# A change to a kernel

A Trainium2 kernel in raw Bass. Each change is traced through the code before it is run; then its result is given, and at the end why.

## The inputs

From the reference program:

~~~python
kernel_name = 'mk_lm_tower_d1_tok_ids768_r4_19dda6'
~~~

The reference program's inputs, by name, type and shape:

~~~text
x: int32 [8, 256]
L0_tok_embed_table: float32 [12565, 64]
L0_tok_proj_up: float32 [192, 64]
L0_attn_Wq: float32 [192, 192]
L0_attn_bq: float32 [192]
L0_attn_Wk: float32 [192, 192]
L0_attn_bk: float32 [192]
L0_attn_Wv: float32 [192, 192]
L0_attn_bv: float32 [192]
L0_ffn_Wg: float32 [192, 4]
L0_ffn_bg: float32 [4]
L0_ffn_We: float32 [4, 192, 4]
L0_ffn_be: float32 [4, 4]
L0_ffn_W1: float32 [4, 4, 192, 768]
L0_ffn_b1: float32 [4, 4, 768]
L0_ffn_W2: float32 [4, 4, 768, 192]
L0_ffn_b2: float32 [4, 4, 192]
L0_ffn_Wp: float32 [192, 192]
L0_ffn_bp: float32 [192]
L0_ffn_gamma: float32 [192]
L0_ffn_beta: float32 [192]
~~~

## The kernel

This version passes the check below. Parts that the changes do not touch are left out, as marked.

~~~python
from contextlib import ExitStack
import numpy as np
import concourse.bass as bass
from concourse import mybir
F32 = mybir.dt.float32
F16 = mybir.dt.float16
BF16 = mybir.dt.bfloat16
I32 = mybir.dt.int32
U32 = mybir.dt.uint32
ALU = mybir.AluOpType
ACT = mybir.ActivationFunctionType
AX = mybir.AxisListType
P = 128
EPS = 1e-5
def at_least(eng, sem, count):
    if isinstance(count, int) and count <= 0:
        return
    eng.wait_ge(sem, count)
def lm_tower(nc, x, table, proj, Wq, bq, Wk, bk, Wv, bv, Wg, bg, We, be, W1, b1, W2, b2, Wp, bp, gamma, beta, out):
    B, S = x.shape
    VOCAB, RANK = table.shape
    D = proj.shape[0]
    G, E = We.shape[0], We.shape[2]
    H = W1.shape[3]
    NT = B * S // P
    TOKENS = NT * P
    CB = S // P
    DR = D - P
    D1 = D + 1
    R1 = RANK + 1
    DL = D + 4 * (1 + G)
    EX = G * E
    K = 2
    HC = H // P
    C = 1 + G
    SLOTS = 4
    ROUNDS = -(-(K * TOKENS // P + EX - 1) // SLOTS)
    ST = ROUNDS * SLOTS
    STP = ST + 2 * SLOTS
    GROUP = 8
    LOAD1, LOAD2 = 64, 16
    BUSY = 9
    LATE = 3
    EARLY = (B - LATE) * CB
    FULL = K * TOKENS // P // SLOTS
    AHEAD = (FULL + 1) * SLOTS - 1
    assert (CB, RANK, K) == (2, 64, 2) and HC * P == H and S == CB * P
    ROW = D + DR
    HB = HC // 2
    x_rows = nc.dram_tensor("x_rows", [TOKENS, ROW], F32).ap()
    y_rows = nc.dram_tensor("y_rows", [K * TOKENS + SLOTS * P, D], F32).ap()
    with ExitStack() as ctx:
        def sb(name, shape, dt=F32):
            return ctx.enter_context(nc.sbuf_tensor(name, shape, dt))
        def sem(name):
            return ctx.enter_context(nc.semaphore(name))
        diff = sb("diff", [P, P])
        ident = sb("ident", [P, P])
        before = sb("before", [P, P], BF16)
        ones = sb("ones", [P, P], BF16)
        lane = sb("lane", [P, P], F16)
        rank4 = sb("rank4", [P, G])
        step_i = sb("step_i", [P, 3], I32)
        step_f = sb("step_f", [P, 2])
        later = sb("later", [P, SLOTS - 1])
        fill = sb("fill", [P, SLOTS - 1])
        carry = sb("carry", [P, EX, NT])
        row_id = sb("row_id", [P, K, NT])
        dump = sb("dump", [P, ROUNDS, SLOTS])
        ids = sb("ids", [P, NT], I32)
# ... lines 71 to 73 left out
        PT = sb("PT", [P, CB, DL])
# ... lines 75 to 106 left out
        ve = sb("ve", [P, 3 + LATE, CB])
        sd = sb("sd", [P, 3 + LATE, CB])
        rs = sb("rs", [P, 3 + LATE, CB])
        tn = sb("tn", [P, 3 + LATE, CB])
        lg = sb("lg", [P, NT * C, 4])
        runs_known, steps_known, pos_step = (sem(n) for n in ("runs_known", "steps_known", "pos_step"))
        rows_done = sem("rows_done")
        hot_own, hot_row = sem("hot_own"), sem("hot_row")
        experts_counted, experts_mm, tokens_known = (sem(n) for n in (
            "experts_counted", "experts_mm", "tokens_known"))
        lx = sb("lx", [P, NT * C, 4])
        r4 = sb("r4", [P, NT * C])
        pr = sb("pr", [P, NT, C, 4])
        pmax = sb("pmax", [P, NT, C])
        first = sb("first", [P, NT, C, 4])
        pr_v, first_v = (a[:, :, :, :].rearrange("p i c e -> p (i c) e") for a in (pr, first))
        pmax_v = pmax[:, :, :].rearrange("p i c -> p (i c)")
        key = sb("key", [P, NT * C, 4])
        kmax = sb("kmax", [P, NT * C])
        pg2 = sb("pg2", [P, NT, G])
        second = sb("second", [P, NT, G])
        gmax2 = sb("gmax2", [P, NT])
        sel = sb("sel", [P, K, NT, EX])
        both = sb("both", [P, NT, EX], BF16)
        wg_ = sb("wg_", [P, NT, G])
        wk = sb("wk", [P, K, NT])
        upto = sb("upto", [P, EX, NT])
        count_i = sb("count_i", [P, 2, EX], I32)
        tiles_e = sb("tiles_e", [P, EX])
        end_e = sb("end_e", [P, EX])
        unit = sb("unit", [P, EX])
        base_e = sb("base_e", [P, EX])
        run_i = sb("run_i", [P, 2, SLOTS - 1], I32)
        run = sb("run", [P, SLOTS - 1])
        run_end = sb("run_end", [P, SLOTS - 1])
        run_step = sb("run_step", [P, SLOTS - 1])
        skipped = sb("skipped", [P, SLOTS - 1])
        tile_of = sb("tile_of", [P, 1])
        beyond = sb("beyond", [P, SLOTS - 1, K * NT])
        moved = sb("moved", [P, K * NT])
        slot_h = sb("slot_h", [P, K * NT], F16)
        step_h = sb("step_h", [P, K * NT], F16)
        rows_h = sb("rows_h", [P, K * NT], F16)
        past = sb("past", [P, EX])
        expert_f = sb("expert_f", [P, 1])
        expert = sb("expert", [1, STP], I32)
        tiles_used = sb("tiles_used", [1, 1], I32)
        steps_loaded = sb("steps_loaded", [1, 1], I32)
        place = sb("place", [P, NT, EX])
        placed = sb("placed", [P, K, NT, EX])
        slot_f = sb("slot_f", [P, K * NT])
        slot_i = sb("slot_i", [P, K * NT], I32)
        slot_t = sb("slot_t", [P, 2, K * NT], I32)
        slot_p = sb("slot_p", [P, 2, K * NT])
        inv = sb("inv", [P, 4, ST])
        token_of = sb("token_of", [P, STP], I32)
        dest_of = sb("dest_of", [P, ST], I32)
        mixw = sb("mixw", [P, NT, D + EX + 1])
        wsel = sb("wsel", [P, NT, EX])
        token_i = [sb(f"token_i{u}", [P, 1], I32) for u in range(SLOTS)]
# ... lines 167 to 175 left out
        ys = sb("ys", [P, K, NT, D])
        room = ys[:, 0, :, :].rearrange("p i d -> p (i d)").bitcast(F16)
        hot_lane = room[:, 0:K * NT * P].rearrange("p (m l) -> p m l", l=P)
        hot_tile = room[:, K * NT * P:K * NT * (P + ST)].rearrange("p (m t) -> p m t", t=ST)
        stats_w = sb("stats_w", [P, 2, 8])
        ss3, ve3, sd3_s, rs3, tn3 = (sb(n, [P, NT]) for n in ("ss3", "ve3", "sd3_s", "rs3", "tn3"))
# ... lines 182 to 186 left out
        pA = [ctx.enter_context(nc.psum_tensor(f"pA{u}", [P, 1024], F32)) for u in range(2)]
        pX = [ctx.enter_context(nc.psum_tensor(f"pX{u}", [P, 512], F32)) for u in range(2)]
        pY = [ctx.enter_context(nc.psum_tensor(f"pY{u}", [P, 512], F32)) for u in range(2)]
        def units(v, j):
            return pA[v][:, 512 * (j // HB) + j % HB * P:512 * (j // HB) + (j % HB + 1) * P]
# ... lines 192 to 213 left out
        def ps_y(i):
            banks = [pY[0], pY[1], pA[0][:, 0:512], pA[0][:, 512:1024], pA[1][:, 0:512], pA[1][:, 512:1024]]
            return banks[i // 2 % 6][:, i % 2 * D:(i % 2 + 1) * D]
        GROUPS = [(0, 4), (4, 8), (8, 12), (12, 14), (14, 16)]
        ROOT_AT = {hi + 4: (g, lo, hi) for g, (lo, hi) in enumerate(GROUPS)}
# ... lines 219 to 222 left out
        consts, idle_set, warm_set = sem("consts"), sem("idle_set"), sem("warm_set")
        dve_done = sem("dve_done")
# ... lines 225 to 242 left out
        lg_ready, lg_exp = sem("lg_ready"), sem("lg_exp")
        picked, counted = sem("picked"), sem("counted")
        hot, inv_mm, routed, pool_done, slots_known, ends_known, experts_known, proj_twice = (sem(n) for n in (
            "hot", "inv_mm", "routed", "pool_done", "slots_known", "ends_known", "experts_known", "proj_twice"))
# ... lines 247 to 265 left out
        STEPS = B + 3
        def stage(s, off):
            return 0 <= s - off < B
        def norms(s):
            return slice(0, 2 if stage(s, 3) else 1) if s < B else slice(3, 3 + LATE)
        def tiles_in_use(eng):
            eng.wait_ge(experts_known, 1)
            return eng.value_load(tiles_used[0:1, 0:1], min_val=FULL * SLOTS, max_val=ST)
        block = ctx.enter_context(nc.Block())
        @block.sync
        def _(sp):
# ... lines 277 to 298 left out
            for b in range(B):
                sp.wait_ge(x2_done, b + 1)
                rows = slice(CB * b, CB * b + CB)
                sp.dma_start(x_store[:, rows, 0:D], x2[:, rows, :]).then_inc(x2_out, 16)
                sp.dma_start(x_store[:, rows, D:ROW], x2[:, rows, P:D]).then_inc(x2_out, 16)
            sp.wait_ge(b2p_ev, 1)
            sp.dma_start(Wp_r[DR:DR + EX, :], b2p[:, :]).then_inc(b2p_in, 16)
            sp.wait_ge(experts_known, 1)
            sp.wait_ge(runs_known, 1)
            def load(t, u):
                e = sp.value_load(expert[0:1, bass.ds(t, 1)], min_val=0, max_val=EX - 1)
                sp.dma_start(W1_m[u][:, :], W1_e[bass.ds(e, 1), 0:P, :].rearrange("a d h -> (a d) h")).then_inc(w1_in[u], 16)
                for n in range(2):
                    sp.dma_start(W1_r[u][n * DR:(n + 1) * DR, :],
                                 W1_e[bass.ds(e, 1), P:D, n * H // 2:(n + 1) * H // 2].rearrange("a d h -> (a d) h")).then_inc(w1_in[u], 16)
                with nc.allow_non_contiguous_dma(reason="one expert's bias in columns"):
                    sp.dma_start(b1_s[u][:, :], b1_e[bass.ds(e, 1), :].rearrange("a (j p) -> p (a j)", p=P)).then_inc(w1_in[u], 16)
                sp.dma_start(W2_s[u][:, :, :], W2_e[bass.ds(e, 1)].rearrange("a p j d -> (a p) j d")).then_inc(w2_in[u], 16)
# ... lines 317 to 320 left out
            def renew(t, v):
                new = sp.value_load(expert[0:1, bass.ds(t, 1)], min_val=0, max_val=EX - 1)
                old = sp.value_load(expert[0:1, bass.ds(t - SLOTS, 1)], min_val=0, max_val=EX - 1)
                with sp.If(new != old):
                    load(t, v)
                with sp.Else():
                    sp.sem_inc(w1_in[v], LOAD1)
                    sp.sem_inc(w2_in[v], LOAD2)
            def body(t, u):
                sp.wait_ge(down_mm, t)
                renew(t + SLOTS - 1, (u + SLOTS - 1) % SLOTS)
# ... lines 332 to 357 left out
        def _(pool):
            iota = dict(allow_small_or_imprecise_dtypes=True)
            pool.iota(diff[:, :], [[1, P]], base=0, channel_multiplier=-1, **iota).then_inc(consts, 1)
            pool.iota(step_i[:, 0:1], [[0, 1]], base=0, channel_multiplier=1).then_inc(consts, 1)
            pool.wait_ge(ids_in, 16)
            for i in range(NT):
                pool.indirect_dma_start(emb[:, i, :], None, table, bass.IndirectOffsetOnAxis(
                    ap=ids[:, i:i + 1].bitcast(U32), axis=0)).then_inc(gathered[i // CB], 16)
            pool.iota(lane[:, :], [[1, P]], base=0, channel_multiplier=0, **iota).then_inc(consts, 1)
            pool.iota(rank4[:, :], [[-1, G]], base=G, channel_multiplier=0, **iota).then_inc(consts, 1)
            pool.iota(fill[:, :], [[-1, SLOTS - 1]], base=SLOTS - 1, channel_multiplier=0, **iota).then_inc(consts, 1)
            pool.iota(row_id[:, 0, :], [[1, NT]], base=1, channel_multiplier=NT, **iota).then_inc(consts, 1)
            pool.iota(row_id[:, 1, :], [[-1, NT]], base=-1, channel_multiplier=-NT, **iota).then_inc(consts, 1)
            pool.iota(dump[:, :, :], [[0, ROUNDS], [P, SLOTS]], base=K * TOKENS, channel_multiplier=1, **iota).then_inc(consts, 1)
            pool.memset(token_of[:, ST:STP], 0).then_inc(consts, 1)
            for i in range(NT):
                if i % CB == 0:
                    pool.wait_ge(norm2, i // CB + 1)
                ins = pool.tensor_scalar(x2[:, i, 0:D], h2[:, i, :], mu2[:, i:i + 1], rs2[:, i:i + 1], ALU.subtract, ALU.mult)
                if i % CB == CB - 1:
                    ins.then_inc(x2_done, 1)
            pool.wait_ge(ends_known, 1)
            pool.wait_ge(masks, 3)
            pool.wait_ge(runs_known, 1)
            steps = [0]
            def linked(ins):
                steps[0] += 1
                ins.then_inc(pool_done, 1)
                pool.wait_ge(pool_done, steps[0])
            linked(pool.tensor_tensor(skipped[:, :], later[:, :], run[:, :], ALU.mult))
            into = step_f[:, 0:1]
            for k in range(SLOTS - 1):
                linked(pool.tensor_tensor(tile_of[:, :], into, skipped[:, k:k + 1], ALU.add))
                into = tile_of[:, :]
            linked(pool.tensor_tensor(past[:, :], tile_of[:, :].to_broadcast([P, EX]), end_e[:, :], ALU.subtract))
            linked(pool.tensor_scalar(past[:, :], past[:, :], 0.0, None, ALU.is_ge))
            width = EX // 2
            while width:
                into = past[:, 0:width] if width > 1 else expert_f[:, :]
                linked(pool.tensor_tensor(into, past[:, 0:width], past[:, width:2 * width], ALU.add))
                width //= 2
            pool.tensor_scalar(expert_f[:, :], expert_f[:, :], float(EX - 1), None, ALU.min).then_inc(experts_counted, 1)
            pool.tensor_copy(rows_h[:, :], row_id[:, :, :].rearrange("p k i -> p (k i)")).then_inc(rows_done, 1)
            pool.wait_ge(rows_done, 1)
            for q in range(K * NT // GROUP):
                ms = slice(q * GROUP, (q + 1) * GROUP)
                pool.wait_ge(hot_own, q + 1)
                pool.tensor_tensor(hot_tile[:, ms, :], hot_tile[:, ms, :],
                                   rows_h[:, ms].unsqueeze(2).to_broadcast([P, GROUP, ST]), ALU.mult).then_inc(hot_row, 1)
            pool.wait_ge(tokens_known, 1)
            pool.wait_ge(x2_out, 32 * B)
            def gather(t, u):
                pool.tensor_copy(token_i[u][:, :], token_of[:, bass.ds(t, 1)]).then_inc(token_copied, 1)
                pool.wait_ge(token_copied, t + 1)
                pool.sem_inc(pool_passed, 1)
                pool.indirect_dma_start(xg[u][:, :], None, x_rows, bass.IndirectOffsetOnAxis(
                    ap=token_i[u][:, :].bitcast(U32), axis=0)).then_inc(tok_in[u], 16)
            for t in range(SLOTS):
                gather(t, t)
            pool.wait_ge(tail_in, 48)
            pool.wait_ge(x2_done, B)
            pool.tensor_tensor(h2[:, :, :], h2[:, :, :], bet[:, :].unsqueeze(1).to_broadcast([P, NT, D]),
                               ALU.add).then_inc(resid, 1)
            pool.wait_ge(xs_mm, 1)
            gather(SLOTS, 0)
            pool.wait_ge(routed, 1)
            def body(t, u, i):
                at_least(pool, sent[u], 16 * i)
                pool.tensor_copy(dest_i[u][:, :], dest_of[:, bass.ds(t, 1)]).then_inc(dest_copied, 1)
                pool.wait_ge(dest_copied, t + 1)
                pool.wait_ge(y_ev, t + 1)
                pool.sem_inc(pool_passed, 1)
                pool.indirect_dma_start(y_rows, bass.IndirectOffsetOnAxis(
                    ap=dest_i[u][:, :].bitcast(U32), axis=0), yo[u][:, :], None).then_inc(sent[u], 16)
                pool.wait_ge(xs_mm, t + 2)
                gather(t + SLOTS + 1, (u + 1) % SLOTS)
# ... lines 434 to 448 left out
        def _(act):
            def copy(dst, src, s=None):
                ins = nc.scalar.activation(dst, src, ACT.Copy)
                if s is not None:
                    ins.then_inc(s, 1)
            loads = [0]
            def load_table(function):
                loads[0] += 1
                nc.scalar.activation(idle[:, loads[0]:loads[0] + 1], idle[:, 0:1], function)
            def exponentials(lo, hi):
                act.wait_ge(lg_ready, 1 if lo == 0 else 2)
                nc.scalar.activation(lg[:, C * lo:C * hi, :], lx[:, C * lo:C * hi, :], ACT.Exp).then_inc(lg_exp, 1)
            act.wait_ge(projT_mm, 1)
            act.wait_ge(zeros, 1)
# ... lines 463 to 469 left out
            def low_turned(b):
                act.wait_ge(low_mm, b + 1)
                copy(lowT[:, b, :], ps_low, low_ev)
            def roots(s, count):
                act.wait_ge(var12, count)
                nc.scalar.activation(sd[:, norms(s), :], ve[:, norms(s), :], ACT.Sqrt).then_inc(sd12, 1)
            low_turned(0)
            for s in range(STEPS):
# ... lines 478 to 508 left out
                if s == 1:
# ... lines 510 to 513 left out
                    act.wait_ge(M1_mm, 1)
                    nc.scalar.activation(M1T[0:R1, :], ps_m1, ACT.Copy, scale=float(D) ** -0.5).then_inc(M1_ev, 1)
                    act.wait_ge(gates_mm, 1)
                    copy(M2[0:R1, D:DL], ps_M2g, M2_ev)
                    for c in range(CB):
                        rows = slice(c * RANK, (c + 1) * RANK)
                        copy(PT[rows, c, D:DL], ps_PTg[rows, :], PT_done)
                if s == B:
                    load_table(ACT.Exp)
# ... lines 523 to 528 left out
            copy(b2T_r[:, :], ps_2r, b2T_ev)
            exponentials(EARLY, NT)
            load_table(ACT.Gelu)
            act.wait_ge(b2p_mm, 1)
            copy(b2p[:, :], ps_2p, b2p_ev)
            act.wait_ge(experts_mm, 1)
            copy(expert[:, :], ps_experts)
            copy(tiles_used[:, :], end_e[0:1, EX - 1:EX], experts_known)
            def body(t, u, loads):
                v = u % 2
                act.wait_ge(up_mm, t + 1)
                at_least(act, down_mm, t - 1)
                act.wait_ge(w1_in[u], loads)
                for j in range(HC):
                    ins = nc.scalar.activation(hT[v][:, j * P:(j + 1) * P], units(v, j), ACT.Gelu, bias=b1_s[u][:, j:j + 1])
                ins.then_inc(gelu_done, 1)
            for u in range(SLOTS):
                body(u, u, LOAD1)
            with act.Fori(1, FULL) as i:
                for u in range(SLOTS):
                    body(i * SLOTS + u, u, LOAD1 * (i + 1))
            used = tiles_in_use(act)
            with act.Fori(FULL, ROUNDS) as i:
                for u in range(SLOTS):
                    with act.If(used > i * SLOTS + u):
                        body(i * SLOTS + u, u, LOAD1 * (i + 1))
            load_table(ACT.Sqrt)
            def scaled(i):
                act.wait_ge(ys_in[i // CB], 16)
                nc.scalar.activation(ys[:, 0, i, :], ys[:, 0, i, :], ACT.Copy, scale=wk[:, 0, i:i + 1]).then_inc(y1w, 1)
            def turned_mix(j):
                act.wait_ge(mixT_mm, j + 1)
                at_least(act, proj_mm, j - 1)
                copy(mixT_m[:, j % 2, :], pX[j % 2][:, 0:P])
                copy(mixT_r[:, j % 2, :], pX[j % 2][0:DR + EX + 1, P:2 * P], mixT_ev)
            def square(i):
                act.wait_ge(proj_mm, i // 2 * 2 + 2)
                nc.scalar.activation(ys[:, 1, i, :], ps_y(i), ACT.Square, accum_out=ss3[:, i:i + 1]).then_inc(squared, 1)
            for i in range(NT + 5):
                if i in ROOT_AT:
                    g, lo, hi = ROOT_AT[i]
                    act.wait_ge(var3, g + 1)
                    nc.scalar.activation(sd3_s[:, lo:hi], ve3[:, lo:hi], ACT.Sqrt).then_inc(sd3, 1)
                if i < NT:
                    scaled(i)
# ... lines 574 to 578 left out
        def _(dve):
            made = [0]
            def link(ins):
                made[0] += 1
                ins.then_inc(dve_done, 1)
                dve.wait_ge(dve_done, made[0])
# ... lines 585 to 595 left out
            nc.vector.memset(carry[:, :, 0:1], 0.0)
            dve.wait_ge(consts, 1)
            nc.vector.tensor_scalar(ident[:, :], diff[:, :], 0.0, None, ALU.is_equal).then_inc(masks, 1)
            dve.wait_ge(proj_in, 16)
            nc.vector.tensor_copy(proj_s[:, :, 1, :], proj_s[:, :, 0, :]).then_inc(proj_twice, 1)
            nc.vector.tensor_scalar(before[:, :], diff[:, :], 0.0, -1.0, ALU.is_gt, ALU.add).then_inc(masks, 1)
            dve.wait_ge(consts, 2)
            nc.vector.tensor_scalar(step_i[:, 1:2], step_i[:, 0:1], 2, None, ALU.arith_shift_right)
            link(nc.vector.tensor_scalar(step_i[:, 2:3], step_i[:, 0:1], SLOTS - 1, None, ALU.bitwise_and))
# ... lines 605 to 611 left out
            for c in range(CB):
                rows = slice(c * RANK, (c + 1) * RANK)
                ins = nc.vector.tensor_scalar(PcT[rows, c, :], projT[rows, :], pmean[rows, 6:7], None, ALU.subtract)
            ins.then_inc(PcT_done, 1)
            dve.wait_ge(mean_mm, 1)
            nc.vector.tensor_tensor(Pc[:, :, :], proj_s[:, :, 0, :], ps_mean.unsqueeze(1).to_broadcast([D // 2, 2, RANK]),
                                    ALU.subtract).then_inc(Pc_done, 1)
            dve.wait_ge(vkq_in, 112)
            nc.vector.tensor_copy(vkqc[:, :, :, RANK:R1], vkq[:, :, :, D:D1]).then_inc(kq_bias, 1)
            def root_input(n, ready):
                nc.vector.tensor_scalar(ve[:, n, :], mv[:, n, :, 1], EPS, 0.25, ALU.add, ALU.mult).then_inc(ready, 1)
            def newton(n):
                link(nc.vector.tensor_tensor(tn[:, n, :], rs[:, n, :], ve[:, n, :], ALU.mult))
                return nc.vector.tensor_tensor(tn[:, n, :], tn[:, n, :], sd[:, n, :], ALU.add)
            def inverse_root(n, root, count):
                dve.wait_ge(root, count)
                link(nc.vector.reciprocal(rs[:, n, :], sd[:, n, :]))
                link(newton(n))
                link(nc.vector.reciprocal(rs[:, n, :], tn[:, n, :]))
            V = nc.vector
            def exponents(lo, hi, n):
                rows = slice(C * lo, C * hi)
                N = C * (hi - lo)
                lg_v = lg[:, rows, :].rearrange("p (i c) e -> p i (c e)", c=C)
                link(V.tensor_tensor(lg_v, raw[:, lo:hi, :], rs2[:, lo:hi].unsqueeze(2).to_broadcast([P, hi - lo, 4 * C]), ALU.mult))
                link(V.tensor_tensor(lg_v, lg_v, gate_b[:, :, :].rearrange("p c e -> p (c e)").unsqueeze(1).to_broadcast(
                    [P, hi - lo, 4 * C]), ALU.add))
                link(V.tensor_reduce(r4[:, rows], lg[:, rows, :], AX.X, ALU.max))
                V.tensor_tensor(lx[:, rows, :], lg[:, rows, :], r4[:, rows].unsqueeze(2).to_broadcast([P, N, 4]),
                                ALU.subtract).then_inc(lg_ready, 1)
            def probabilities(lo, hi, n):
                rows = slice(C * lo, C * hi)
                N = C * (hi - lo)
                dve.wait_ge(lg_exp, n)
                link(V.tensor_reduce(r4[:, rows], lg[:, rows, :], AX.X, ALU.add))
                link(V.reciprocal(r4[:, rows], r4[:, rows]))
                link(V.tensor_tensor(pr_v[:, rows, :], lg[:, rows, :], r4[:, rows].unsqueeze(2).to_broadcast([P, N, 4]),
                                     ALU.mult))
            def top(chosen, best, prob, n, keys, kbest):
                link(V.tensor_reduce(best, prob, AX.X, ALU.max))
                link(V.tensor_tensor(chosen, prob, best.unsqueeze(2).to_broadcast([P, n, 4]), ALU.is_equal))
                link(V.tensor_tensor(keys, chosen, rank4[:, :].unsqueeze(1).to_broadcast([P, n, 4]), ALU.mult))
                link(V.tensor_reduce(kbest, keys, AX.X, ALU.max))
                return V.tensor_tensor(chosen, keys, kbest.unsqueeze(2).to_broadcast([P, n, 4]), ALU.is_equal)
            def pick(lo, hi):
                rows, tiles, n = slice(C * lo, C * hi), slice(lo, hi), hi - lo
                link(top(first_v[:, rows, :], pmax_v[:, rows], pr_v[:, rows, :], C * n, key[:, rows, :], kmax[:, rows]))
                link(V.scalar_tensor_tensor(out=pg2[:, tiles, :], in0=first[:, tiles, 0, :], scalar=-4.0,
                                            in1=pr[:, tiles, 0, :], op0=ALU.mult, op1=ALU.add))
                link(top(second[:, tiles, :], gmax2[:, tiles], pg2[:, tiles, :], n, key[:, 0:n, :], kmax[:, 0:n]))
                for k, group in enumerate((first[:, tiles, 0, :], second[:, tiles, :])):
                    ins = V.tensor_tensor(sel[:, k, tiles, :].rearrange("p i (g e) -> p i g e", g=G),
                                          group.unsqueeze(3).to_broadcast([P, n, G, E]), first[:, tiles, 1:C, :], ALU.mult)
                link(ins)
                return V.tensor_tensor(both[:, tiles, :], sel[:, 0, tiles, :], sel[:, 1, tiles, :], ALU.add)
            for s in range(STEPS):
                if stage(s, 3):
# ... lines 669 to 672 left out
                if stage(s, 0):
# ... lines 674 to 677 left out
                    dve.wait_ge(h_read, s + 1)
                else:
                    link(ins)
                if s >= B:
                    for c in range(CB):
                        ins = V.bn_aggr(mv[:, 3 + s - B, c, :], stats[:, 1, c, :])
                    link(ins)
                    if s == B:
                        dve.wait_ge(gate_b_in, 32)
                        dve.wait_ge(consts, 9)
                        exponents(0, EARLY, 1)
                        probabilities(0, EARLY, 1)
                        link(pick(0, EARLY))
                    continue
                ns = norms(s)
                for n in range(ns.start, ns.stop):
                    for c in range(CB):
                        ins = V.bn_aggr(mv[:, n, c, :], stats[:, n, c, :])
# ... lines 696 to 700 left out
                for c in range(CB):
                    ins = V.tensor_scalar(lh[:, b % 2, c, 0:RANK], emb[:, CB * b + c, :], rs[:, 0, c:c + 1], None, ALU.mult)
                ins.then_inc(l_done, 1)
                if stage(s, 3):
                    tiles = slice(CB * (s - 3), CB * (s - 2))
                    V.tensor_copy(mu2[:, tiles], mv[:, 1, :, 0])
                    link(V.tensor_copy(rs2[:, tiles], rs[:, 1, :]))
                    dve.sem_inc(norm2, 1)
                if s == 0:
                    dve.wait_ge(gmean_mm, 1)
                    V.tensor_tensor(gates_c[:, :, :], gates[:, :, :, :].rearrange("p a c e -> p a (c e)"),
                                    ps_gmean.unsqueeze(1).to_broadcast([D // 2, 2, 4 * C]), ALU.subtract).then_inc(gates_done, 1)
            ns = norms(B + 2)
            root_input(ns, var12)
            inverse_root(ns, sd12, B + 1)
            V.tensor_copy(mu2[:, EARLY:NT].rearrange("p (b c) -> p b c", c=CB), mv[:, ns, :, 0])
            link(V.tensor_copy(rs2[:, EARLY:NT].rearrange("p (b c) -> p b c", c=CB), rs[:, ns, :]))
            dve.sem_inc(norm2, LATE)
            exponents(EARLY, NT, 2)
            probabilities(EARLY, NT, 2)
            pick(EARLY, NT).then_inc(picked, 1)
            dve.wait_ge(counted, 1)
            link(V.tensor_tensor_scan(upto[:, :, :].rearrange("p e i -> p (e i)"),
                                      carry[:, :, :].rearrange("p e i -> p (e i)"),
                                      ps_tot.rearrange("p e i -> p (e i)"), 0.0, ALU.mult, ALU.add))
            link(V.tensor_scalar(count_i[:, 0, :], upto[:, :, NT - 1], float(P - 1), None, ALU.add))
            link(V.tensor_scalar(count_i[:, 1, :], count_i[:, 0, :], 7, None, ALU.arith_shift_right))
            link(V.tensor_copy(tiles_e[:, :], count_i[:, 1, :]))
            link(V.tensor_tensor_scan(end_e[:, :], unit[:, :], tiles_e[:, :], 0.0, ALU.mult, ALU.add))
            link(V.tensor_tensor(base_e[:, :], end_e[:, :], tiles_e[:, :], ALU.subtract))
            V.tensor_scalar(base_e[:, :], base_e[:, :], float(P), None, ALU.mult).then_inc(ends_known, 1)
            dve.wait_ge(ends_known, 1)
            V.tensor_tensor(run_i[:, 0, :], end_e[:, EX - 1:EX].to_broadcast([P, SLOTS - 1]), fill[:, :], ALU.add)
            link(V.tensor_tensor(upto[:, :, :], upto[:, :, :], base_e[:, :].unsqueeze(2).to_broadcast([P, EX, NT]), ALU.add))
            V.tensor_scalar(run_i[:, 1, :], run_i[:, 0, :], 2, None, ALU.arith_shift_right)
            link(V.tensor_tensor(place[:, :, :], ps_rank, upto[:, :, :].rearrange("p e i -> p i e"), ALU.add))
            V.tensor_scalar(steps_loaded[:, :], end_e[0:1, EX - 1:EX], float(AHEAD), None, ALU.max)
            V.tensor_copy(run[:, :], run_i[:, 1, :]).then_inc(runs_known, 1)
            link(V.tensor_tensor(placed[:, :, :, :], sel[:, :, :, :],
                                 place[:, :, :].unsqueeze(1).to_broadcast([P, K, NT, EX]), ALU.mult))
            V.tensor_tensor_scan(run_end[:, :], unit[:, 0:SLOTS - 1], run[:, :], 0.0, ALU.mult, ALU.add)
            V.tensor_scalar(run_step[:, :], run[:, :], -float(SLOTS), 1.0, ALU.mult, ALU.add)
            link(V.tensor_reduce(slot_f[:, :], placed[:, :, :, :].rearrange("p k i e -> p (k i) e"), AX.X, ALU.add))
            link(V.tensor_copy(slot_i[:, :], slot_f[:, :]))
            V.tensor_scalar(slot_t[:, 0, :], slot_i[:, :], 7, None, ALU.arith_shift_right)
            link(V.tensor_scalar(slot_t[:, 1, :], slot_i[:, :], P - 1, None, ALU.bitwise_and))
            V.tensor_copy(slot_p[:, :, :], slot_t[:, :, :]).then_inc(slots_known, 1)
            dve.wait_ge(slots_known, 1)
            pairs = [P, SLOTS - 1, K * NT]
            def one_hots(hots, numbers, lo, hi):
                shape = [P, hi - lo, hots.shape[2]]
                return V.tensor_tensor(hots[:, lo:hi, :], lane[:, 0:shape[2]].unsqueeze(1).to_broadcast(shape),
                                       numbers[:, lo:hi].unsqueeze(2).to_broadcast(shape), ALU.is_equal)
            def hot_lanes(lo, hi):
                one_hots(hot_lane, slot_h, lo, hi).then_inc(hot, hi - lo)
            V.tensor_copy(slot_h[:, :], slot_p[:, 1, :])
            link(V.tensor_tensor(beyond[:, :, :], slot_p[:, 0, :].unsqueeze(1).to_broadcast(pairs),
                                 run_end[:, :].unsqueeze(2).to_broadcast(pairs), ALU.is_ge))
            V.tensor_tensor(beyond[:, :, :], beyond[:, :, :], run_step[:, :].unsqueeze(2).to_broadcast(pairs),
                            ALU.mult).then_inc(pos_step, 1)
            hot_lanes(0, GROUP)
            dve.wait_ge(pos_step, 1)
            V.tensor_reduce(moved[:, :], beyond[:, :, :].rearrange("p k m -> p m k"), AX.X, ALU.add).then_inc(pos_step, 1)
            dve.wait_ge(pos_step, 2)
            V.scalar_tensor_tensor(out=step_h[:, :], in0=slot_p[:, 0, :], scalar=float(SLOTS), in1=moved[:, :],
                                   op0=ALU.mult, op1=ALU.add).then_inc(steps_known, 1)
            dve.wait_ge(steps_known, 1)
            one_hots(hot_tile, step_h, 0, GROUP).then_inc(hot_own, 1)
            for lo in range(GROUP, K * NT, GROUP):
                one_hots(hot_tile, step_h, lo, lo + GROUP).then_inc(hot_own, 1)
                if lo == GROUP:
                    hot_lanes(lo, lo + GROUP)
            for lo in range(2 * GROUP, K * NT, GROUP // 2):
                hot_lanes(lo, lo + GROUP // 2)
            dve.wait_ge(inv_mm, 1)
            V.tensor_scalar(inv[:, 0, :], ps_inv, 0.0, float(TOKENS), ALU.is_lt, ALU.mult)
            link(V.tensor_scalar(inv[:, 1, :], ps_inv, -1.0, None, ALU.mult))
            link(V.tensor_tensor(inv[:, 1, :], inv[:, 1, :], ps_inv, ALU.max))
            V.tensor_scalar(token_of[:, 0:ST], inv[:, 1, :], -1.0, 0.0, ALU.add, ALU.max).then_inc(tokens_known, 1)
            V.tensor_scalar(inv[:, 2, :], inv[:, 1, :], 0.5, None, ALU.is_gt)
            link(V.tensor_tensor(inv[:, 3, :], inv[:, 1, :], inv[:, 0, :], ALU.add))
            spare = dump[:, :, :].rearrange("p a b -> p (a b)")
            link(V.scalar_tensor_tensor(out=inv[:, 3, :], in0=inv[:, 3, :], scalar=-1.0, in1=spare,
                                        op0=ALU.add, op1=ALU.subtract))
            link(V.tensor_tensor(inv[:, 3, :], inv[:, 3, :], inv[:, 2, :], ALU.mult))
            V.tensor_tensor(dest_of[:, :], inv[:, 3, :], spare, ALU.add).then_inc(routed, 1)
            for k, (group, gw) in enumerate(((first[:, :, 0, :], pmax[:, :, 0]), (second[:, :, :], gmax2[:, :]))):
                link(V.tensor_tensor(wg_[:, :, :], group, pmax[:, :, 1:C], ALU.mult))
                link(V.tensor_reduce(wk[:, k, :], wg_[:, :, :], AX.X, ALU.add))
                link(V.tensor_tensor(wk[:, k, :], wk[:, k, :], gw, ALU.mult))
            for k in range(K):
                V.tensor_tensor(placed[:, k, :, :], sel[:, k, :, :],
                                wk[:, k, :].unsqueeze(2).to_broadcast([P, NT, EX]), ALU.mult)
            link(V.tensor_copy(wsel[:, :, :], sel[:, 0, :, :]))
            link(V.tensor_tensor(mixw[:, :, D:D + EX], placed[:, 0, :, :], placed[:, 1, :, :], ALU.add))
            def turned(t, v):
                dve.wait_ge(xs_mm, t + 1)
                at_least(dve, up_mm, t - 1)
                V.tensor_copy(xs[v][:, :], pX[v][:, 0:2 * P]).then_inc(xs_ev, 1)
            turned(0, 0)
            turned(1, 1)
            def body(t, u, i):
                v = u % 2
                turned(t + 2, v)
                dve.wait_ge(down_mm, t + 1)
                at_least(dve, sent[u], 16 * i)
                V.tensor_copy(yo[u][:, :], pY[v][:, 0:D]).then_inc(y_ev, 1)
            for u in range(SLOTS):
                body(u, u, 0)
            dve.wait_ge(b2p_in, 16)
            weights = ((0, Wp_m[:, :], slice(0, P)), (1, Wp_r[:, :], slice(0, DR + EX + 1)))
            for n, w, rows in weights:
                ins = V.bn_stats(stats_w[rows, n, 0:6], w)
            link(ins)
            for n, w, rows in weights:
# ... lines 816 to 829 left out
            def mix(i):
                dve.wait_ge(y1w, i + 1)
                V.scalar_tensor_tensor(out=mixw[:, i, 0:D], in0=ys[:, 1, i, :], scalar=wk[:, 1, i:i + 1],
                                       in1=ys[:, 0, i, :], op0=ALU.mult, op1=ALU.add).then_inc(mix_done, 1)
            def scaled_down(i):
                dve.wait_ge(proj_mm, i + 1)
                V.scalar_tensor_tensor(out=fin[:, i, :], in0=ps_y(i), scalar=rs3[:, i:i + 1], in1=gam[:, :],
                                       op0=ALU.mult, op1=ALU.mult).then_inc(z_done, 1)
                if i % CB == CB - 1:
                    tiles = slice(i + 1 - CB, i + 1)
                    dve.wait_ge(z_done, i + 1)
                    V.tensor_tensor(fin[:, tiles, :], fin[:, tiles, :], h2[:, tiles, :], ALU.add).then_inc(fin_done, 1)
            pending = []
            for i in range(NT + 5):
                if i in ROOT_AT:
                    g, lo, hi = ROOT_AT[i]
                    dve.wait_ge(squared, hi)
                    V.tensor_scalar(ve3[:, lo:hi], ss3[:, lo:hi], 0.25 / D, 0.25 * EPS, ALU.mult, ALU.add).then_inc(var3, 1)
                if i < NT:
                    mix(i)
# ... lines 850 to 862 left out
        def _(pe):
            def two(out_ap, m_l, m_r, r_l, r_r):
                pe.matmul(out_ap, m_l, r_l, start=True, stop=False)
                return pe.matmul(out_ap, m_r, r_r, start=False, stop=True)
            def fill_idle(count, tile):
                for _ in range(count):
                    pe.matmul(pX[0][:, 0:P], tile, tile, start=True, stop=True)
# ... lines 870 to 896 left out
            def halves(out_ap, lhsT, rhs):
                for c in range(2):
                    mm = pe.matmul(out_ap, lhsT(c), rhs(c), start=(c == 0), stop=(c == 1))
                return mm
# ... lines 901 to 916 left out
            def low_turn(b):
                pe.wait_ge(gathered[b], 16 * CB)
                at_least(pe, low_ev, b)
                pe.transpose(ps_low, emb[:, CB * b:CB * b + CB, :].rearrange("p c r -> p (c r)"),
                             ident[:, :]).then_inc(low_mm, 1)
# ... lines 922 to 988 left out
            for m in range(K * NT):
                pe.wait_ge(hot, (m // (GROUP // 2) + 1) * (GROUP // 2) if m >= 2 * GROUP else (m // GROUP + 1) * GROUP)
                pe.wait_ge(hot_row, m // GROUP + 1)
                mm = pe.matmul(ps_inv, hot_lane[:, m, :], hot_tile[:, m, :], start=(m == 0), stop=(m == K * NT - 1))
            mm.then_inc(inv_mm, 1)
            def keep_busy(scratch):
                for _ in range(BUSY):
                    pe.matmul(scratch, ident[:, :], ident[:, :], start=True, stop=True)
            keep_busy(pA[1][:, 0:P])
            def turn(t, u, loads):
                v = u % 2
                pe.wait_ge(tok_in[u], loads)
                at_least(pe, xs_ev, t - 1)
                pe.transpose(pX[v][:, 0:P], xg[u][:, 0:P], ident[:, :])
                pe.transpose(pX[v][:, P:2 * P], xg[u][:, P:ROW], ident[:, :]).then_inc(xs_mm, 1)
# ... lines 1004 to 1017 left out
            def down(t, u, loads):
                v = u % 2
                pe.wait_ge(w2_in[u], loads)
                pe.wait_ge(gelu_done, t + 1)
                at_least(pe, y_ev, t - 1)
                for j in range(HC):
                    mm = pe.matmul(pY[v][:, 0:D], hT[v][:, j * P:(j + 1) * P], W2_s[u][:, j, :],
                                   start=(j == 0), stop=(j == HC - 1))
                mm.then_inc(down_mm, 1)
# ... lines 1027 to 1029 left out
            def next_up(t, u, i):
                up(t + 1, (u + 1) % SLOTS, LOAD1 * (i + (2 if u == SLOTS - 1 else 1)))
            def next_turn(t, u, i):
                turn(t + 2, (u + 2) % SLOTS, 16 * (i + (2 if u >= SLOTS - 2 else 1)))
            def body(t, u, i):
                next_turn(t, u, i)
                next_up(t, u, i)
                down(t, u, LOAD2 * (i + 1))
# ... lines 1038 to 1065 left out
_INS = ["x", "L0_tok_embed_table", "L0_tok_proj_up", "L0_attn_Wq", "L0_attn_bq", "L0_attn_Wk", "L0_attn_bk", "L0_attn_Wv",
        "L0_attn_bv", "L0_ffn_Wg", "L0_ffn_bg", "L0_ffn_We", "L0_ffn_be", "L0_ffn_W1", "L0_ffn_b1", "L0_ffn_W2",
        "L0_ffn_b2", "L0_ffn_Wp", "L0_ffn_bp", "L0_ffn_gamma", "L0_ffn_beta"]
def kernel(**inputs):
# ... lines 1070 to 1073 left out
    for name in _INS:
        a = np.ascontiguousarray(inputs[name])
        arrays[f"in_{name}_dram"] = a
        args.append(nc.dram_tensor(f"in_{name}_dram", a.shape, mybir.dt.from_np(a.dtype), kind="ExternalInput").ap())
    shape = (*inputs["x"].shape, inputs["L0_tok_proj_up"].shape[0])
    out = nc.dram_tensor("out_0_dram", shape, F32, kind="ExternalOutput").ap()
# ... lines 1080 to 1083 left out
~~~

## The check

Each version is built for the chip and then run in the instruction-level simulator with its race detector on. The run must end, and the outputs must be finite and agree with the reference within bounds. A version can fail by a data race, a semaphore race, a deadlock, NaN or inf, wrong values, a read of memory that it has not written, or a refusal by the build. The simulator fills memory that was never written with NaN and refuses most reads of bytes that still belong to an earlier tile.

## Change 1, to the kernel above

~~~diff
--- before.py
+++ after.py
@@ -38,6 +38,7 @@
     ST = ROUNDS * SLOTS
     STP = ST + 2 * SLOTS
     GROUP = 8
+    LOWEST = -3.0e38
     LOAD1, LOAD2 = 64, 16
     BUSY = 9
     LATE = 3
@@ -110,16 +111,16 @@
         tn = sb("tn", [P, 3 + LATE, CB])
         lg = sb("lg", [P, NT * C, 4])
         runs_known, steps_known, pos_step = (sem(n) for n in ("runs_known", "steps_known", "pos_step"))
-        rows_done = sem("rows_done")
         hot_own, hot_row = sem("hot_own"), sem("hot_row")
         experts_counted, experts_mm, tokens_known = (sem(n) for n in (
             "experts_counted", "experts_mm", "tokens_known"))
         lx = sb("lx", [P, NT * C, 4])
         r4 = sb("r4", [P, NT * C])
-        pr = sb("pr", [P, NT, C, 4])
         pmax = sb("pmax", [P, NT, C])
+        lx_t, lg_t = (a[:, :, :].rearrange("p (i c) e -> p i c e", c=C) for a in (lx, lg))
+        pg1 = sb("pg1", [P, NT, G])
         first = sb("first", [P, NT, C, 4])
-        pr_v, first_v = (a[:, :, :, :].rearrange("p i c e -> p (i c) e") for a in (pr, first))
+        first_v = first[:, :, :, :].rearrange("p i c e -> p (i c) e")
         pmax_v = pmax[:, :, :].rearrange("p i c -> p (i c)")
         key = sb("key", [P, NT * C, 4])
         kmax = sb("kmax", [P, NT * C])
@@ -132,7 +133,6 @@
         wk = sb("wk", [P, K, NT])
         upto = sb("upto", [P, EX, NT])
         count_i = sb("count_i", [P, 2, EX], I32)
-        tiles_e = sb("tiles_e", [P, EX])
         end_e = sb("end_e", [P, EX])
         unit = sb("unit", [P, EX])
         base_e = sb("base_e", [P, EX])
@@ -146,7 +146,6 @@
         moved = sb("moved", [P, K * NT])
         slot_h = sb("slot_h", [P, K * NT], F16)
         step_h = sb("step_h", [P, K * NT], F16)
-        rows_h = sb("rows_h", [P, K * NT], F16)
         past = sb("past", [P, EX])
         expert_f = sb("expert_f", [P, 1])
         expert = sb("expert", [1, STP], I32)
@@ -154,10 +153,9 @@
         steps_loaded = sb("steps_loaded", [1, 1], I32)
         place = sb("place", [P, NT, EX])
         placed = sb("placed", [P, K, NT, EX])
-        slot_f = sb("slot_f", [P, K * NT])
         slot_i = sb("slot_i", [P, K * NT], I32)
         slot_t = sb("slot_t", [P, 2, K * NT], I32)
-        slot_p = sb("slot_p", [P, 2, K * NT])
+        slot_p = sb("slot_p", [P, K * NT])
         inv = sb("inv", [P, 4, ST])
         token_of = sb("token_of", [P, STP], I32)
         dest_of = sb("dest_of", [P, ST], I32)
@@ -397,13 +395,6 @@
                 linked(pool.tensor_tensor(into, past[:, 0:width], past[:, width:2 * width], ALU.add))
                 width //= 2
             pool.tensor_scalar(expert_f[:, :], expert_f[:, :], float(EX - 1), None, ALU.min).then_inc(experts_counted, 1)
-            pool.tensor_copy(rows_h[:, :], row_id[:, :, :].rearrange("p k i -> p (k i)")).then_inc(rows_done, 1)
-            pool.wait_ge(rows_done, 1)
-            for q in range(K * NT // GROUP):
-                ms = slice(q * GROUP, (q + 1) * GROUP)
-                pool.wait_ge(hot_own, q + 1)
-                pool.tensor_tensor(hot_tile[:, ms, :], hot_tile[:, ms, :],
-                                   rows_h[:, ms].unsqueeze(2).to_broadcast([P, GROUP, ST]), ALU.mult).then_inc(hot_row, 1)
             pool.wait_ge(tokens_known, 1)
             pool.wait_ge(x2_out, 32 * B)
             def gather(t, u):
@@ -534,6 +525,13 @@
             act.wait_ge(experts_mm, 1)
             copy(expert[:, :], ps_experts)
             copy(tiles_used[:, :], end_e[0:1, EX - 1:EX], experts_known)
+            row_of = row_id[:, :, :].rearrange("p k i -> p (k i)")
+            act.wait_ge(consts, 9)
+            for q in range(K * NT // GROUP):
+                act.wait_ge(hot_own, q + 1)
+                for m in range(q * GROUP, (q + 1) * GROUP):
+                    ins = nc.scalar.activation(hot_tile[:, m, :], hot_tile[:, m, :], ACT.Copy, scale=row_of[:, m:m + 1])
+                ins.then_inc(hot_row, 1)
             def body(t, u, loads):
                 v = u % 2
                 act.wait_ge(up_mm, t + 1)
@@ -639,14 +637,6 @@
                 link(V.tensor_reduce(r4[:, rows], lg[:, rows, :], AX.X, ALU.max))
                 V.tensor_tensor(lx[:, rows, :], lg[:, rows, :], r4[:, rows].unsqueeze(2).to_broadcast([P, N, 4]),
                                 ALU.subtract).then_inc(lg_ready, 1)
-            def probabilities(lo, hi, n):
-                rows = slice(C * lo, C * hi)
-                N = C * (hi - lo)
-                dve.wait_ge(lg_exp, n)
-                link(V.tensor_reduce(r4[:, rows], lg[:, rows, :], AX.X, ALU.add))
-                link(V.reciprocal(r4[:, rows], r4[:, rows]))
-                link(V.tensor_tensor(pr_v[:, rows, :], lg[:, rows, :], r4[:, rows].unsqueeze(2).to_broadcast([P, N, 4]),
-                                     ALU.mult))
             def top(chosen, best, prob, n, keys, kbest):
                 link(V.tensor_reduce(best, prob, AX.X, ALU.max))
                 link(V.tensor_tensor(chosen, prob, best.unsqueeze(2).to_broadcast([P, n, 4]), ALU.is_equal))
@@ -655,9 +645,15 @@
                 return V.tensor_tensor(chosen, keys, kbest.unsqueeze(2).to_broadcast([P, n, 4]), ALU.is_equal)
             def pick(lo, hi):
                 rows, tiles, n = slice(C * lo, C * hi), slice(lo, hi), hi - lo
-                link(top(first_v[:, rows, :], pmax_v[:, rows], pr_v[:, rows, :], C * n, key[:, rows, :], kmax[:, rows]))
-                link(V.scalar_tensor_tensor(out=pg2[:, tiles, :], in0=first[:, tiles, 0, :], scalar=-4.0,
-                                            in1=pr[:, tiles, 0, :], op0=ALU.mult, op1=ALU.add))
+                N = C * n
+                link(V.scalar_tensor_tensor(out=key[:, rows, :], in0=lx[:, rows, :], scalar=0.0,
+                                            in1=rank4[:, :].unsqueeze(1).to_broadcast([P, N, 4]),
+                                            op0=ALU.is_equal, op1=ALU.mult))
+                link(V.tensor_reduce(kmax[:, rows], key[:, rows, :], AX.X, ALU.max))
+                link(V.tensor_tensor(first_v[:, rows, :], key[:, rows, :], kmax[:, rows].unsqueeze(2).to_broadcast([P, N, 4]),
+                                     ALU.is_equal))
+                link(V.scalar_tensor_tensor(out=pg2[:, tiles, :], in0=first[:, tiles, 0, :], scalar=LOWEST,
+                                            in1=lx_t[:, tiles, 0, :], op0=ALU.mult, op1=ALU.add))
                 link(top(second[:, tiles, :], gmax2[:, tiles], pg2[:, tiles, :], n, key[:, 0:n, :], kmax[:, 0:n]))
                 for k, group in enumerate((first[:, tiles, 0, :], second[:, tiles, :])):
                     ins = V.tensor_tensor(sel[:, k, tiles, :].rearrange("p i (g e) -> p i g e", g=G),
@@ -686,7 +682,6 @@
                         dve.wait_ge(gate_b_in, 32)
                         dve.wait_ge(consts, 9)
                         exponents(0, EARLY, 1)
-                        probabilities(0, EARLY, 1)
                         link(pick(0, EARLY))
                     continue
                 ns = norms(s)
@@ -717,21 +712,22 @@
             link(V.tensor_copy(rs2[:, EARLY:NT].rearrange("p (b c) -> p b c", c=CB), rs[:, ns, :]))
             dve.sem_inc(norm2, LATE)
             exponents(EARLY, NT, 2)
-            probabilities(EARLY, NT, 2)
             pick(EARLY, NT).then_inc(picked, 1)
+            dve.wait_ge(lg_exp, 2)
+            V.tensor_reduce(r4[:, :], lg[:, :, :], AX.X, ALU.add)
             dve.wait_ge(counted, 1)
             link(V.tensor_tensor_scan(upto[:, :, :].rearrange("p e i -> p (e i)"),
                                       carry[:, :, :].rearrange("p e i -> p (e i)"),
                                       ps_tot.rearrange("p e i -> p (e i)"), 0.0, ALU.mult, ALU.add))
             link(V.tensor_scalar(count_i[:, 0, :], upto[:, :, NT - 1], float(P - 1), None, ALU.add))
             link(V.tensor_scalar(count_i[:, 1, :], count_i[:, 0, :], 7, None, ALU.arith_shift_right))
-            link(V.tensor_copy(tiles_e[:, :], count_i[:, 1, :]))
-            link(V.tensor_tensor_scan(end_e[:, :], unit[:, :], tiles_e[:, :], 0.0, ALU.mult, ALU.add))
-            link(V.tensor_tensor(base_e[:, :], end_e[:, :], tiles_e[:, :], ALU.subtract))
-            V.tensor_scalar(base_e[:, :], base_e[:, :], float(P), None, ALU.mult).then_inc(ends_known, 1)
+            tiles_e = count_i[:, 1, :]
+            link(V.tensor_tensor_scan(end_e[:, :], unit[:, :], tiles_e, 0.0, ALU.mult, ALU.add))
+            V.tensor_tensor(base_e[:, :], end_e[:, :], tiles_e, ALU.subtract).then_inc(ends_known, 1)
             dve.wait_ge(ends_known, 1)
             V.tensor_tensor(run_i[:, 0, :], end_e[:, EX - 1:EX].to_broadcast([P, SLOTS - 1]), fill[:, :], ALU.add)
-            link(V.tensor_tensor(upto[:, :, :], upto[:, :, :], base_e[:, :].unsqueeze(2).to_broadcast([P, EX, NT]), ALU.add))
+            link(V.scalar_tensor_tensor(out=upto[:, :, :], in0=base_e[:, :].unsqueeze(2).to_broadcast([P, EX, NT]),
+                                        scalar=float(P), in1=upto[:, :, :], op0=ALU.mult, op1=ALU.add))
             V.tensor_scalar(run_i[:, 1, :], run_i[:, 0, :], 2, None, ALU.arith_shift_right)
             link(V.tensor_tensor(place[:, :, :], ps_rank, upto[:, :, :].rearrange("p e i -> p i e"), ALU.add))
             V.tensor_scalar(steps_loaded[:, :], end_e[0:1, EX - 1:EX], float(AHEAD), None, ALU.max)
@@ -740,11 +736,12 @@
                                  place[:, :, :].unsqueeze(1).to_broadcast([P, K, NT, EX]), ALU.mult))
             V.tensor_tensor_scan(run_end[:, :], unit[:, 0:SLOTS - 1], run[:, :], 0.0, ALU.mult, ALU.add)
             V.tensor_scalar(run_step[:, :], run[:, :], -float(SLOTS), 1.0, ALU.mult, ALU.add)
-            link(V.tensor_reduce(slot_f[:, :], placed[:, :, :, :].rearrange("p k i e -> p (k i) e"), AX.X, ALU.add))
-            link(V.tensor_copy(slot_i[:, :], slot_f[:, :]))
+            with nc.allow_low_precision(reason="whole numbers, one of them not zero"):
+                link(V.tensor_reduce(slot_i[:, :], placed[:, :, :, :].rearrange("p k i e -> p (k i) e"), AX.X, ALU.add))
             V.tensor_scalar(slot_t[:, 0, :], slot_i[:, :], 7, None, ALU.arith_shift_right)
             link(V.tensor_scalar(slot_t[:, 1, :], slot_i[:, :], P - 1, None, ALU.bitwise_and))
-            V.tensor_copy(slot_p[:, :, :], slot_t[:, :, :]).then_inc(slots_known, 1)
+            V.tensor_copy(slot_h[:, :], slot_t[:, 1, :])
+            V.tensor_copy(slot_p[:, :], slot_t[:, 0, :]).then_inc(slots_known, 1)
             dve.wait_ge(slots_known, 1)
             pairs = [P, SLOTS - 1, K * NT]
             def one_hots(hots, numbers, lo, hi):
@@ -753,8 +750,7 @@
                                        numbers[:, lo:hi].unsqueeze(2).to_broadcast(shape), ALU.is_equal)
             def hot_lanes(lo, hi):
                 one_hots(hot_lane, slot_h, lo, hi).then_inc(hot, hi - lo)
-            V.tensor_copy(slot_h[:, :], slot_p[:, 1, :])
-            link(V.tensor_tensor(beyond[:, :, :], slot_p[:, 0, :].unsqueeze(1).to_broadcast(pairs),
+            link(V.tensor_tensor(beyond[:, :, :], slot_p[:, :].unsqueeze(1).to_broadcast(pairs),
                                  run_end[:, :].unsqueeze(2).to_broadcast(pairs), ALU.is_ge))
             V.tensor_tensor(beyond[:, :, :], beyond[:, :, :], run_step[:, :].unsqueeze(2).to_broadcast(pairs),
                             ALU.mult).then_inc(pos_step, 1)
@@ -762,7 +758,7 @@
             dve.wait_ge(pos_step, 1)
             V.tensor_reduce(moved[:, :], beyond[:, :, :].rearrange("p k m -> p m k"), AX.X, ALU.add).then_inc(pos_step, 1)
             dve.wait_ge(pos_step, 2)
-            V.scalar_tensor_tensor(out=step_h[:, :], in0=slot_p[:, 0, :], scalar=float(SLOTS), in1=moved[:, :],
+            V.scalar_tensor_tensor(out=step_h[:, :], in0=slot_p[:, :], scalar=float(SLOTS), in1=moved[:, :],
                                    op0=ALU.mult, op1=ALU.add).then_inc(steps_known, 1)
             dve.wait_ge(steps_known, 1)
             one_hots(hot_tile, step_h, 0, GROUP).then_inc(hot_own, 1)
@@ -784,6 +780,10 @@
                                         op0=ALU.add, op1=ALU.subtract))
             link(V.tensor_tensor(inv[:, 3, :], inv[:, 3, :], inv[:, 2, :], ALU.mult))
             V.tensor_tensor(dest_of[:, :], inv[:, 3, :], spare, ALU.add).then_inc(routed, 1)
+            link(V.reciprocal(pmax_v, r4[:, :]))
+            link(V.tensor_tensor(pg1[:, :, :], second[:, :, :], lg_t[:, :, 0, :], ALU.mult))
+            link(V.tensor_reduce(gmax2[:, :], pg1[:, :, :], AX.X, ALU.add))
+            link(V.tensor_tensor(gmax2[:, :], gmax2[:, :], pmax[:, :, 0], ALU.mult))
             for k, (group, gw) in enumerate(((first[:, :, 0, :], pmax[:, :, 0]), (second[:, :, :], gmax2[:, :]))):
                 link(V.tensor_tensor(wg_[:, :, :], group, pmax[:, :, 1:C], ALU.mult))
                 link(V.tensor_reduce(wk[:, k, :], wg_[:, :, :], AX.X, ALU.add))
~~~

### Trace

1. Hunks in order.
- `LOWEST = -3.0e38` is added.
- `rows_done`, `pr`, `tiles_e`, `rows_h` and `slot_f` go. `lx_t`, `lg_t` (views of `lx`, `lg`) and `pg1` arrive. `slot_p` shrinks to [P, K*NT].
- Pool loses the `rows_h` copy and the `hot_tile` multiply loop, with `hot_row`.
- ScalarE gains `wait_ge(consts, 9)` and a loop over `hot_tile[:, m, :]` with scale `row_of[:, m:m+1]`, incrementing `hot_row`.
- VectorE loses `probabilities` and its `dve.wait_ge(lg_exp, n)`. `pick` now reads `lx` and `rank4`.
- Both calls of `probabilities` go. `wait_ge(lg_exp, 2)` and a reduce into `r4` come after `picked`.
- `tiles_e` becomes `count_i[:, 1, :]`. The `base_e` scaling folds into the `upto` update.
- `slot_i` is written directly by the reduce. `slot_h` is copied from `slot_t[:, 1, :]`, and `slot_p` holds tile numbers only.
- After `routed`, `pmax_v`, `pg1` and `gmax2` are computed.

2. `LOWEST`. Does `first * LOWEST + lx` overflow? With first = 1 it gives about -3.0e38, inside fp32 range. With first = 0 it gives -0 + lx = lx. Finite in both cases.

3. Space. Five tensors disappear or shrink and `pg1` adds NT*G floats, while `pr` frees NT*C*4 floats. Usage falls.

4. ScalarE loop, `consts`. Pool increments: diff 1, step_i 2, lane 3, rank4 4, fill 5, row_id 6 and 7, dump 8, token_of memset 9. The wait for 9 covers both halves of `row_id`. The scale is a [P,1] fp32 SBUF operand, the same form as `scaled` uses with `wk`. The fp16 output is in SBUF, so the PSUM write rule does not apply.

5. ScalarE loop, handshake. For q = 0, `hot_own >= 1` follows `one_hots(hot_tile, step_h, 0, GROUP)`; m = 0..7 are scaled and the last increments `hot_row` to 1. PE at m = 0 waits `hot_row >= 1`. In the middle, q = 1 waits for 2, which is the first trip of the `lo` loop; the last q waits for K*NT/GROUP. VectorE makes 1 + (K*NT/GROUP - 1) increments, so the count matches. The increment sits on the last of eight instructions of a strict FIFO engine, so it stands for the group. Each m touches its own columns, so the in-place accesses do not cross instructions.

6. Can this loop deadlock? ScalarE reaches it after `experts_mm`. VectorE's path to the last `hot_own` needs `counted` and its own chain, and no later ScalarE step. If PE issued the `experts_mm` matmul after the `ps_inv` loop, there would be a cycle. That issue point is not among the printed PE lines and is left open. The Gelu bodies need `up_mm`, which follows the gathers and so `tokens_known`; they come after this loop.

7. `hot_tile` aliases `ys[:, 0]`. Those bytes are rewritten for the mix only after the expert stage, which descends from `inv_mm`. PE's wait on `hot_row` precedes its reads, so the ScalarE writes are finished by then.

8. Removed wait. The old sequence was `exponents(0, EARLY, 1)`, then `probabilities`, whose first line was `dve.wait_ge(lg_exp, n)`. ScalarE increments `lg_exp` only after `act.wait_ge(lg_ready, ...)`, so that wait also proved the `lx` write complete. The question is what proves it now.

9. The last instruction of `exponents` is `V.tensor_tensor(lx[:, rows, :], lg[:, rows, :], ...)` with `.then_inc(lg_ready, 1)`. It is not wrapped in `link`, so VectorE does not wait on `dve_done` for it. The next line is `link(pick(0, EARLY))`. Python evaluates `pick` first: it makes slices and `N`, then issues `V.scalar_tensor_tensor(out=key[:, rows, :], in0=lx[:, rows, :], scalar=0.0, ...)`. The `link` around this instruction waits after it, not before it.

10. Traced with values for rows 0 to C*EARLY: link after the reduce into `r4` (satisfied); subtract writes `lx`, `lg_ready` goes 0 to 1 on completion; then the `is_equal` instruction reads the same `lx` bytes. No VectorE wait on `lg_ready` is printed anywhere in the path, and no instruction stands between. The Trainium skill's VectorE page, on the DRAIN, says that a same-engine read after write is not safe without a semaphore and measures a stale tail of a tile just written. Issue order therefore does not close this.

11. Second use: `exponents(EARLY, NT, 2)` then directly `pick(EARLY, NT)`. `dve.wait_ge(lg_exp, 2)` now follows `pick`, too late for its first `lx` read. The same pair is unordered on rows C*EARLY to C*NT. The later read through `lx_t` is behind several links and is covered by queue order plus those waits.

12. Other effects of the move. ScalarE reads `lx` while VectorE reads it: two reads, no conflict. `r4` is overwritten after `lg_exp >= 2`, and in-order ScalarE makes both halves of `lg` complete. The reduce into `r4` has no link of its own, but many links follow it before `V.reciprocal(pmax_v, r4[:, :])`.

13. Selection values. The row maximum minus itself is exactly 0, so key holds its rank and ties take the highest rank. The second choice by logits orders as probabilities do, apart from rounding ties. The weight `gmax2` becomes exp(second) times the reciprocal of the group sum, and the first weight is 1 times that reciprocal. The mathematics agrees.

14. `ends_known` now marks the unscaled `base_e`. Pool reads `end_e`, written before by a linked scan. `upto = base_e * 128 + upto` runs after VectorE's own wait on `ends_known`. The in-place update has equal patterns. `run_i[:, 0, :]` keeps its intervening link before it is read.

15. `slot_i`: one selected entry is nonzero, so the int32 reduce output is whole, and the low-precision permission surrounds it. `slot_h` is issued before `slot_p`, whose increment is awaited through `slots_known`. VectorE is FIFO, so `slot_h` is ready for `hot_lanes`, and `slot_p[:, :]` is the tile half that `beyond` and `step_h` need.

16. Weighing. The arithmetic and the new `hot_row` chain hold as printed, with the place of `experts_mm` unseen. The `lx` read after write in steps 9 to 11 is present on every schedule, because no semaphore joins the two instructions. It is met first, in the early half at s == B. The forecast is that the race detector reports `lx`, written by the subtract of `exponents` and read by the first instruction of `pick`.

Verdict before the run: it fails with a data race (chance of passing: 5 in 100).

### Result

The version failed with a data race.

~~~text
RaceCondition: Single-core race (core 0)
READ(lx) without proper synchronization with prior op WRITE(lx) which is DVE instruction #159, but this READ is only synchronized with DVE instructions through #158.
Prior Instruction I-2435 : DVE TensorTensor wait:S[dve_done]>=55 out=[dt.float32@lx_set:[[320, 128], [1, 200]]] in=[dt.float32@lg_set:[[320, 128], [1, 200]], dt.float32@r4_set:[[80, 128], [1, 50], [0, 4]]] op=AluOpType.subtract  update:S[lg_ready]++1
Current Instruction I-2436 : DVE TensorScalarPtr out=[dt.float32@key_set:[[320, 128], [1, 200]]] in=[dt.float32@lx_set:[[320, 128], [1, 200]], 0, dt.float32@rank4_set:[[4, 128], [0, 50], [1, 4]]] op0=AluOpType.is_equal reverse0=False op1=AluOpType.mult reverse1=False apply_transpose=False is_tensor_scalar_addr=False is_scalar_tensor_tensor=True is_tensor_tensor_scan=False negate_second_output=False  update:S[dve_done]++1
~~~

## Trying a fix

Steps 9 to 11 found this fault. I-2435 is DVE #159, the `lx` subtract updating `lg_ready`; I-2436 is the first `key` instruction of `pick`, synchronized only through #158. A wait for `n` inside `exponents` serves both calls and also orders the two `lg_ready` increments.

~~~diff
--- before.py
+++ after.py
@@ -638,4 +638,5 @@
                 V.tensor_tensor(lx[:, rows, :], lg[:, rows, :], r4[:, rows].unsqueeze(2).to_broadcast([P, N, 4]),
                                 ALU.subtract).then_inc(lg_ready, 1)
+                dve.wait_ge(lg_ready, n)
             def top(chosen, best, prob, n, keys, kbest):
                 link(V.tensor_reduce(best, prob, AX.X, ALU.max))
~~~

The calls pass `n` as 1 and 2, matching the total number of `lg_ready` increments, so each wait covers its own subtract and cannot wait for a later event. ScalarE's wait for 1 stays safe because the second increment is ordered after the first. The remaining risk is a fault hidden by the first stop, chiefly the unprinted PE position of `experts_mm` relative to the `ps_inv` loop. The other printed chains appear ordered. Chance of passing: 85 in 100.

The patched version passed the check.

The pass confirms that the wait for `n` inside `exponents` orders the `lx` read behind its write; the early and the late wait were not tested apart, and the patched version was not run on a chip. It cures the fault. It makes the first instruction of `pick` wait until the subtract completes, which that read needs anyway, and keeps the rest of the change. No other printed place needs mending.

## Why change 1 failed

The Trainium skill's VectorE page gives the rule: the DRAIN does not make a same-engine read after write safe; a semaphore does. Before the change, `dve.wait_ge(lg_exp, n)` gave a path back through ScalarE's wait on `lg_ready`, and `pick` read `pr`. On a chip. The ordering is missing there too, but this read walks the write's own pattern from its head, which is neither case measured on that page, so whether stale values would appear is not settled.

The trace in hindsight. The forecast was right. Steps 8 to 10 decided it, and step 16 placed it in the early half, which the message confirms.

Step 11's second pair, rows C*EARLY to C*NT, is not in the message; it has the same form, and the patched version orders it by the value 2. The place of `experts_mm` left open in step 6 lies in left-out lines. The patched version keeps the ScalarE `hot_tile` loop where the change put it and ends, so no deadlock arises there in the simulator. Its pass also agrees, for this check, with what steps 13 to 15 say of selection, `ends_known` and `slot_i`.

To carry over. When a change removes a VectorE block that waited on another engine, and moves the next read to a buffer written before that block, check that some VectorE wait between the write and that read still depends on the completion of the instruction that wrote it, or that an explicit drain stands between them. A `link` around the reader orders only what comes after the reader.
